# A change to a kernel

A Trainium2 kernel in raw Bass. Each change is traced through the code before it is run; then its result is given, and at the end why.

## The inputs

From the reference program:

~~~python
kernel_name = 'mk_gnn_ffn_d2_gnn_r8_4d6b20'
~~~

The reference program's inputs, by name, type and shape:

~~~text
x: float32 [1250, 512]
src: int32 [21250]
dst: int32 [21250]
L0_gnn_W: float32 [512, 512]
L0_gnn_b: float32 [512]
L0_gnn_gamma: float32 [512]
L0_gnn_beta: float32 [512]
L0_ffn_Wq: float32 [512, 1024]
L0_ffn_bq: float32 [1024]
L0_ffn_keys: float32 [8, 2, 256, 64]
L0_ffn_w_down: float32 [65536, 512]
L0_ffn_w_up: float32 [65536, 512]
L1_gnn_W: float32 [512, 512]
L1_gnn_b: float32 [512]
L1_ffn_W: float32 [8, 512, 512]
~~~

## The kernel

This version passes the check below. Parts that the changes do not touch are left out, as marked.

~~~python
from contextlib import ExitStack
import numpy as np
import concourse.bass as bass
from concourse import mybir
F32 = mybir.dt.float32
F16 = mybir.dt.float16
I32 = mybir.dt.int32
I16 = mybir.dt.int16
U32 = mybir.dt.uint32
ALU = mybir.AluOpType
ACT = mybir.ActivationFunctionType
AX = mybir.AxisListType
P = 128
N = 1250
D = 512
E = 21250
NT = -(-N // P)
NPAD = NT * P
LAST = N - (NT - 1) * P
FT = D // P
H = 8
NK = 256
HK = H * 8
EPS = 1e-5
SPAN = 2 * P
NS = -(-E // SPAN)
TAIL = E - (NS - 1) * SPAN
NO_NODE = 4096
FAR = 1000.0
NOWHERE = 8192.0
EVEN = (NS - 1) // 16 * 16
LAST_EVEN = LAST // 16 * 16
WIN = 32
NW = NPAD // WIN
CODES = NT * WIN
FIXED = 2
KEYS = 2 * (NS + FIXED)
BLOCK = 44
TABLE = 4 * BLOCK
CHUNKS = [(0, 512), (512, 512), (1024, N - 1024)]
SPANS = [(0, 256), (256, 256), (512, 256), (768, 256), (1024, N - 1024)]
PARTS = [(c0, n, o) for c0, n in SPANS for o in range(FT)]
EARLY = (len(SPANS) - 1) * FT
HALVES = {9 + i: (i // 2, i % 2) for i in range(2 * EARLY)}
PART_AFTER = {w: p for w, (p, half) in HALVES.items() if half}
TILES_OF = [2, 4, 6, 8, NT]
ORDER = ["x0", "x1", "x2", "x3", "x4", "w0", "x5", "w1", "x6", "hist", "w2", "degs", "x7", "w3", "x8", "w4", "x9", "w5"]
SUMMED = {"x2": (0, 2), "x3": (2, 4), "w0": (4, 6), "w1": (6, 8), "x6": (8, NT)}
LATE = 8
BATCH = 8
BITS = 7
DEGREES = [(0, 512, 20), (512, 512, 36), (1024, NPAD - 1024, NW)]
FOUR_BANKS = 10
GS = 2
SHARES = 2
COPIED_AHEAD = 2
NG = HK // GS
RING = 10
SPARE = P - LAST
HELD = -(-LAST // SPARE)
WIDTH = -(-HK // (HELD + 1))
OWN = HELD * WIDTH
GUESTS = HK - OWN
NG_LAST = OWN // GS
GROUPS = (NT - 1) * NG + NG_LAST
DB = 4
BINS = 8
ROW = D + 3
ID0 = 2000.0
EARLY_TILES, XR, PER_ROUND = 7, 7, 3
LATE_AT = XR - PER_ROUND
MOST = (NPAD + BINS * (P - 1)) // P
FIRST_ROUND = 1
ROUNDS = FIRST_ROUND + -(-(MOST - EARLY_TILES) // PER_ROUND)
# ... lines 75 to 81 stand in the diff
WIDE = [(0, 512), (512, 512), (1024, NPAD - 1024)]
NU = NT
class Places:
    def __init__(self, y_stats, y_inv, y_norm, y_copy, y_keep, queries, q_lag, scores, s_lag, m_lag, sums):
        self.y_stats, self.y_root, self.y_inv, self.y_norm, self.y_flip = y_stats, y_stats, y_inv, y_norm, y_norm
        self.y_copy, self.y_keep = y_copy, y_keep
        self.queries, self.q_copy = queries, [q + q_lag for q in queries]
        self.scores = scores
        self.s_copy = [s + s_lag for s in scores]
        self.maxes = [s + s_lag + m_lag for s in scores]
        self.finds = [s + s_lag + m_lag + 1 for s in scores]
        self.sums, self.best, self.place, self.codes = sums, sums + 1, sums + 2, sums + 3
        self.match, self.rows, self.index, self.exps, self.softmax = sums + 4, sums + 5, sums + 6, sums + 5, sums + 11
STEADY = Places(-36, -32, -32, -28, 2, [8 * c - 28 for c in range(4)], 4, [4 * h - 24 for h in range(H)], 4, 3, 13)
LATER = {2 + 3 * i: 4 + i for i in range(NT - 4)}
W1_MEANS, W1_CENTRED, LATER_ADD = NG + 3, NG + 6, 3
FIRST = Places(-6, -4, -3, -1, 1, [0, 2, 6, 8], 1, [2 * h + 2 for h in range(H)], 1, 1, 19)
FINAL = Places(-36, -32, -32, -28, 2, [8 * c - 28 for c in range(4)], 4, [4 * h - 24 for h in range(H)], 4, 3, 13)
FINAL.codes, FINAL.match, FINAL.rows, FINAL.index = 15, 16, 16, 17
TABLES, ROUTES, ROUTED, HOSTS, LAST_HOST = 1, 4, 7, 12, 28
GATHER, GATHERED, WEIGHT, WEIGHTED = 18, 20, 25, 27
SECOND = Places(-28, -23, -21, -18, 2, [-16, -12, -8, -4], 4, [2 * h - 8 for h in range(H)], 3, 2, 14)
def at_search(i, g):
    return [(i + a, FINAL if i + a == NT - 1 else (None, FIRST, SECOND, STEADY)[min(i + a, 3)], g - NG * (a - 1)) for a in (1, 2, 3) if i + a < NT and (a < 3 or i + a > 2)]
def groups_of(i):
    return NG if i < NT - 1 else NG_LAST
class AfterTile:
    def __init__(self, i):
        self.add, self.flip, self.stats, self.root, self.copy, self.inv = (9, 10, 10, 11, 12, 14) if i < NT - 1 else (8, 9, 9, 10, 11, 12)
        self.times = [14, 15, 16, 17] if i < NT - 1 else [12, 12, 13, 13]
        self.keep = 20 if i < NT - 1 else 14
UNIT_TILES = [(0, 1), (2, 3), (4, 5), (6, 7), (8, 9)]
PAIRED = 4
TWO_BANKS = (PAIRED - 1) * NU + 4
UNIT_MM, UNIT_ADD, WIDEN = {}, {}, {}
for p_ in range(PAIRED):
    step_, add_ = (5, 6) if p_ < PAIRED - 1 else (3, 4)
    for u_ in range(NU):
        m_ = (2 * p_ + 2) * NG + 22 + step_ * u_
        UNIT_MM[m_], UNIT_ADD[m_ + add_] = p_ * NU + u_, p_ * NU + u_
        if u_ % 4 == 0:
            WIDEN[m_ - 3] = 3 * p_ + u_ // 4
SCALED = {(2 * PAIRED) * NG + 28 + 3 * u_: u_ for u_ in range(NU)}
BEGUN = {(NT - 1) * NG + 21 + u_: u_ for u_ in range(5)}
for q_ in range(3):
    WIDEN[(NT - 1) * NG + (15, 19, 21)[q_]] = 3 * PAIRED + q_
LAST_WIDE = 3 * (PAIRED + 1)
def widened(k, q, s, n):
    if q == LAST_WIDE - 1:
        return k.qT[:, s * 256:s * 256 + n]
    at = q % 2 * 1024 + s * 512
    return k.wide[:, at:at + n]
def units_through(q):
    return q // 3 * NU + (4, 8, NU)[q % 3]
def part_of(m):
    return (m + 2) % 3
class Net:
    pass
def lay_out(nc, ctx, k):
    def sb(name, cols, dt=F32, rows=P):
        return ctx.enter_context(nc.sbuf_tensor(name, [rows, cols], dt))
    k.AT = sb("AT", NT * NPAD)
    k.x = sb("x", NT * D)
    k.big = sb("big", 16 * 1024)
    k.outT = sb("outT", FT * NPAD)
    k.front = sb("front", 11 * 1024)
    k.qk = k.front[:, 0:6144]
    k.y = k.front[:, 6144:6656]
    k.wide = k.front[:, 6656:8704]
    k.yT = k.front[:, 8704:9216]
    k.qT = k.front[:, 9216:9728]
    k.gt = k.front[:, 9728:10240]
    k.h1bc = k.front[:, 10240:11264]
    k.back = sb("back", 2560)
    k.sca = k.back[:, 0:512]
    k.diag = k.back[:, 512:1536]
    k.pick = k.back[:, 1536:2560]
    k.b1 = k.qk[:, 4 * D:5 * D]
    k.xw = k.big[:, 0:5120]
    k.xT = k.big[:, 5120:10240]
# ... lines 162 to 203 left out
    k.both = k.wq[:, (1 + HELD) * P:(1 + 2 * HELD) * P].rearrange("p (h c) -> p h c", c=P)
# ... lines 205 to 212 left out
    k.upper = k.y[:, 0:P]
    k.ones1 = k.y[:, P:2 * P]
# ... lines 215 to 275 left out
    k.sel = piece(96, NT * BINS)
    k.rank = piece(176, NT * BINS)
    k.cnt = [piece(256 + n * BINS, BINS) for n in range(len(BATCHES) - 1)]
# ... lines 279 to 309 left out
    k.RK = [banks[4], banks[1]]
    k.Q = banks[1]
    k.S = k.acc[1][:, 0:1024].rearrange("p (c n) -> p c n", c=2)
# ... lines 313 to 320 left out
    k.F = [k.tr[0][:, :], banks[2], banks[0], banks[3], banks[5], k.tr[1][:, :]]
# ... lines 322 to 326 left out
def program(nc, x_d, xt_d, src_d, dst_d, w0t_d, par_d, wq_d, keys_d, wdu_d, w1_d, b1_d, we_d, out_d):
    k = Net()
    with ExitStack() as ctx:
# ... lines 330 to 387 left out
        k.scaled = sem("scaled")
# ... lines 389 to 453 left out
        k.rank_psum = sem("rank_psum")
        k.pos_ready = sem("pos_ready")
# ... lines 456 to 543 left out
def pool_program(pool, k):
# ... lines 545 to 634 left out
    pool.memset(k.upper, 0.0)
    pool.memset(k.ones1, 1.0)
# ... lines 637 to 639 left out
    pool.affine_select(out=k.upper, in_=k.upper, compare_op=ALU.is_ge, fill=1.0, base=0,
# ... lines 641 to 649 left out
    for n, (a, b) in enumerate(BATCHES):
        pool.wait_ge(k.pos_ready, n + 1)
# ... lines 652 to 683 left out
def act_program(act, k):
# ... lines 685 to 688 left out
    def codes_of(table, bank):
        return act.activation(table[:, 0:2 * NS].rearrange("p (q b) -> p b q", b=2),
                              bank[:, 0:2 * NS].rearrange("p (b q) -> p b q", b=2), copy).then_inc(k.edgeT_done, 1)
# ... lines 692 to 929 left out
    for a, b in BATCHES:
# ... lines 931 to 953 left out
def dve_program(dve, k):
# ... lines 955 to 1074 left out
    def scaled_part(p):
# ... lines 1076 to 1079 left out
        dve.tensor_tensor(k.outT[:, o * NPAD + c0:o * NPAD + c0 + n], k.banks[2 + p % 4][:, 0:n], k.dinvB[:, c0:c0 + n],
                          ALU.mult).then_inc(k.scaled, 1)
# ... lines 1082 to 1207 left out
    def add_unit(n):
        piece = k.agg1[:, n % NU * D:(n % NU + 1) * D]
        bank = k.G[n % 2 if n >= TWO_BANKS else 0]
        dve.wait_ge(k.g_ready, n + 1)
        if n < NU:
            dve.tensor_copy(piece, bank).then_inc(k.g_used, 1)
        else:
            dve.tensor_tensor(piece, piece, bank, ALU.add).then_inc(k.g_used, 1)
# ... lines 1216 to 1351 left out
        both = k.sc[h // 2 % 2]
# ... lines 1353 to 1376 left out
        t2 = k.top[:, HK + at:HK + at + n].rearrange("p (h b) -> p h b", h=hh).unsqueeze(2).to_broadcast(shape)
        dve.tensor_tensor(every.rearrange("p (h a b) -> p h a b", h=hh, a=8), t1, t2, ALU.add)
        rows_of = k.topf[:, 2 * at:2 * (at + n)]
        dve.tensor_copy(rows_of.rearrange("p (c j) -> p c j", c=2),
                        k.topi[:, :].rearrange("p (c j) -> p c j", c=2)[:, :, heads])
        dve.drain()
        for h in range(b * hh, (b + 1) * hh):
            dve.max(k.best[:, h * 8:h * 8 + 8], k.all[:, h * 64:(h + 1) * 64])
        dve.drain()
        for h in range(b * hh, (b + 1) * hh):
            dve.max_index(k.pos[:, h * 8:h * 8 + 8], k.best[:, h * 8:h * 8 + 8], k.all[:, h * 64:(h + 1) * 64])
        dve.drain()
        places = slice(2 * at, 2 * (at + n))
        dve.tensor_scalar(k.posab[:, 2 * at:2 * at + n], k.pos[:, heads], 3, None, ALU.logical_shift_right)
        dve.tensor_scalar(k.posab[:, 2 * at + n:2 * (at + n)], k.pos[:, heads], 7, None, ALU.bitwise_and)
        dve.drain()
        dve.tensor_copy(k.posf[:, places], k.posab[:, places])
        dve.drain()
        marked = k.pickh[:, 8 * 2 * at:8 * 2 * (at + n)]
        dve.tensor_tensor(marked.rearrange("p (j a) -> p j a", a=8),
                          k.posf[:, places].unsqueeze(2).to_broadcast([P, 2 * n, 8]),
                          k.iota8h[:, :].unsqueeze(1).to_broadcast([P, 2 * n, 8]), ALU.is_equal)
        dve.drain()
        marked4 = marked.rearrange("p (h j a) -> p h j a", h=2 * hh, a=8)
        dve.tensor_tensor(marked4, marked4, rows_of.rearrange("p (h a) -> p h a", a=8).unsqueeze(2)
                          .to_broadcast([P, 2 * hh, 8, 8]), ALU.mult)
        dve.drain()
        dve.tensor_reduce(k.iab[:, places], marked.rearrange("p (j a) -> p j a", a=8), AX.X, ALU.add)
        dve.drain()
        dve.scalar_tensor_tensor(k.idx[0][:, heads], k.iab[:, 2 * at:2 * at + n], float(NK),
                                 k.iab[:, 2 * at + n:2 * (at + n)], ALU.mult, ALU.add).then_inc(k.idx_ready, 1)
    y_stats(0)
    y_inv(0)
    for i in range(1, 4):
        add_gelu(i)
    for b in range(SHARES):
        first_pair(4 * b)
        first_pair(4 * b + 2)
        first_part(b)
    sums_of = k.best[:, :].rearrange("p (h a) -> p h a", a=8)
    dve.tensor_tensor(k.sm[:, :].rearrange("p (h a) -> p h a", a=8), sums_of,
                      sums_of[:, :, 0:1].to_broadcast([P, H, 8]), ALU.subtract).then_inc(k.exp_in, 1)
    dve.sem_inc(k.sc_ready, H // 2)
    softmax(0)
    dve.wait_ge(k.degosq_ready, 1)
    dve.reciprocal(k.dri[:, 2 * NT:3 * NT], k.dsq[:, 2 * NT:3 * NT])
    dve.drain()
    for g in range(FIRST.y_stats, 0):
        search_step(1, FIRST, g)
    for i in range(NT):
        tile(i)
    lt8 = k.lt8.rearrange("p (a b) -> p a b", a=BINS)
    dve.tensor_tensor(lt8, k.iota8[:, :].unsqueeze(1).to_broadcast([P, BINS, BINS]),
                      k.iota8[:, :].unsqueeze(2).to_broadcast([P, BINS, BINS]), ALU.is_lt)
    x_add(NT - 1)
    x_stats(NT - 1)
    x_inv(NT - 1)
    dve.drain()
    def row_scales(n):
        a, b = BATCHES[n]
        dve.wait_ge(k.sd4_ready, n + 1)
        inv = k.zxv[:, a:b, D:D + 1]
        less_mean = k.mv[:, a:b].unsqueeze(2)
        dve.reciprocal(inv, k.rs[:, a:b].unsqueeze(2))
        dve.tensor_tensor(k.z0[:, a:b].unsqueeze(2), k.zxv[:, a:b, 0:1], less_mean, ALU.add)
        dve.drain()
        dve.tensor_tensor(k.z0[:, a:b].unsqueeze(2), k.z0[:, a:b].unsqueeze(2), inv, ALU.mult)
        dve.tensor_tensor(k.zxv[:, a:b, D + 1:D + 2], less_mean, inv, ALU.mult)
        dve.drain()
    def binned(a, b, firsts):
        gtb = k.gtb.rearrange("p (t b) -> p t b", t=NT)[:, a:b, :]
        dve.tensor_tensor(gtb, k.bins[:, :].unsqueeze(1).to_broadcast([P, b - a, BINS - 1]),
                          firsts.to_broadcast([P, b - a, BINS - 1]), ALU.is_lt)
        dve.drain()
        dve.tensor_reduce(k.mem[:, a:b], gtb, AX.X, ALU.add)
        dve.drain()
        dve.tensor_tensor(k.sel.rearrange("p (t b) -> p t b", t=NT)[:, a:b, :],
                          k.iota8[:, :].unsqueeze(1).to_broadcast([P, b - a, BINS]),
                          k.mem[:, a:b].unsqueeze(2).to_broadcast([P, b - a, BINS]), ALU.is_equal).then_inc(k.sel_ready, 1)
    def placed(n):
# ... lines 1457 to 1463 stand in the diff
        if n == 0:
            dve.wait_ge(k.ids_ready, 1)
        dve.scalar_tensor_tensor(k.posi[:, a:b], k.mem[:, a:b], float(NT * P), k.posn[:, a:b], ALU.mult, ALU.add)
        dve.drain().then_inc(k.pos_ready, 1)
    def scaled(n):
        a, b = BATCHES[n]
        row_scales(n)
        binned(a, b, k.z0[:, a:b].unsqueeze(2))
        if b < NT:
            dve.drain()
            dve.tensor_reduce(k.cnt[n], k.sel[:, 0:b * BINS].rearrange("p (t b) -> p b t", b=BINS), AX.X,
                              ALU.add).then_inc(k.counted, 1)
    for t in range(NT):
        if t == NT - 1:
            dve.wait_ge(k.wide_ready, LAST_WIDE)
        dve.wait_ge(k.g1_ready, t + 1)
        dve.wait_ge(k.xb_ready, t + 1)
        dve.scalar_tensor_tensor(k.zx[t][:, 0:D], k.F[t % 6], k.dri[:, NT + t:NT + t + 1],
                                 k.x[:, t * D:(t + 1) * D], ALU.mult, ALU.add,
                                 accum_out=k.rsum[:, t:t + 1]).then_inc(k.x3_done, 1)
        if t in SCALES_AFTER:
# ... lines 1485 to 1492 stand in the diff
    dve.tensor_tensor(cmp_, k.RK[1][:, 0:BINS].unsqueeze(2).to_broadcast([P, BINS, NT]),
                      k.thr[:, :].unsqueeze(1).to_broadcast([P, BINS, NT]), ALU.is_gt)
    dve.drain()
    dve.tensor_reduce(k.tiles, cmp_, AX.X, ALU.add)
    dve.drain()
    dve.tensor_tensor(lt8, lt8, k.tiles.unsqueeze(1).to_broadcast([P, BINS, BINS]), ALU.mult)
    dve.drain()
    dve.tensor_reduce(k.base, lt8, AX.X, ALU.add)
    dve.drain()
    cmps = k.cmps.rearrange("p (m b) -> p m b", m=SLOTS)
    dve.tensor_tensor(cmps, k.base.unsqueeze(1).to_broadcast([P, SLOTS, BINS]),
                      k.iotas.unsqueeze(2).to_broadcast([P, SLOTS, BINS]), ALU.is_le)
    dve.drain()
    dve.tensor_reduce(k.binf, cmps, AX.X, ALU.add)
    dve.drain()
    dve.tensor_tensor(cmps, cmps, k.base.unsqueeze(1).to_broadcast([P, SLOTS, BINS]), ALU.mult)
    dve.tensor_scalar(k.bini, k.binf, -1.0, None, ALU.add)
    dve.scalar_tensor_tensor(k.at, k.binf, float(NT), k.iotas, ALU.mult, ALU.add)
    dve.drain()
    dve.tensor_reduce(k.begins, cmps, AX.X, ALU.max)
    dve.drain()
    dve.scalar_tensor_tensor(k.ati, k.at, -float(NT), k.begins, ALU.add, ALU.subtract)
    dve.drain().then_inc(k.places_ready, 1)
    dve.tensor_tensor(k.used, k.base[:, BINS - 1:BINS], k.tiles[:, BINS - 1:BINS], ALU.add)
    dve.drain()
    dve.tensor_scalar(k.less, k.used, -float(EARLY_TILES + PER_ROUND), None, ALU.add)
    dve.drain()
    dve.tensor_scalar(k.begun, k.iota8[:, 0:ROUNDS - FEWEST], float(PER_ROUND), k.less, ALU.mult, ALU.is_lt)
    dve.drain()
    dve.tensor_reduce(k.fullf, k.begun, AX.X, ALU.add)
    dve.drain()
    dve.tensor_scalar(k.rounds, k.fullf, float(FEWEST), None, ALU.add)
    dve.drain().then_inc(k.rounds_ready, 1)
    def finish(m, part, r, stored):
        if stored is not None:
            dve.wait_ge(k.stored[r], stored)
        dve.wait_ge(k.e_ready, m + 1)
        dve.tensor_scalar(k.oid[r], k.xb[r][:, D + 2:ROW], -1.0, ID0, ALU.mult, ALU.add)
        dve.tensor_tensor(k.ob[r], k.xb[r][:, 0:D], k.E[part], ALU.add)
        dve.drain().then_inc(k.x4_done, 1)
    for m in range(2):
        dve.wait_ge(k.loaded[m], 16)
        dve.tensor_scalar(k.zn[part_of(m)], k.xb[m][:, 0:D], k.xb[m][:, D:D + 1], k.xb[m][:, D + 1:D + 2], ALU.mult,
                          ALU.add).then_inc(k.zn_ready, 1)
    rounds = dve.value_load(k.rounds[0:1, 0:1], min_val=FEWEST, max_val=ROUNDS)
    for m in range(EARLY_TILES):
        finish(m, part_of(m), m, None)
    with dve.Fori(FIRST_ROUND, rounds) as q:
        for i in range(PER_ROUND):
            finish(q * PER_ROUND + (LATE_AT + i), i, LATE_AT + i, q * 16)
def pe_program(pe, k):
    ident = k.ident[:, :]
    pe.wait_ge(k.consts, 1)
    def flip_codes(bank, codes):
        for b in range(2):
            ins = pe.transpose(bank[:, b * NS:(b + 1) * NS], codes[:, b * P:(b + 1) * P],
                               k.ident[0:NS, 0:NS])
        return ins
    pe.wait_ge(k.codes_ready, 1)
    flip_codes(k.banks[4], k.emf[:, SPAN:2 * SPAN])
    flip_codes(k.tr[1], k.emf[:, 0:SPAN]).then_inc(k.edgeT_ready, 1)
    pe.matmul(k.banks[3], k.ident[0:NS, :], k.emf[:, 0:D], start=True, stop=True)
    def weight_sums(rows):
        for f in rows:
            ins = pe.matmul(k.banks[2], k.ones, k.w0[:, f * D:(f + 1) * D], start=(f == 0), stop=(f == FT - 1))
        return ins
    pe.wait_ge(k.w_in, 16)
    weight_sums(range(2))
    pe.wait_ge(k.codes_ready, 2)
    flip_codes(k.tr[0], k.code[:, SPAN:2 * SPAN])
    flip_codes(k.banks[5], k.code[:, 0:SPAN]).then_inc(k.edgeT_ready, 1)
    for c in range(2):
        ins = pe.transpose(k.acc[0][0:NW, c * NS:(c + 1) * NS], k.ov[:, (2 + c) * NW:(3 + c) * NW],
                           k.ident[0:NS, 0:NS])
    ins.then_inc(k.lowT_ready, 1)
    weight_sums(range(2, FT)).then_inc(k.wsum_psum, 1)
    pe.wait_ge(k.bounds_ready, 1)
    pe.matmul(k.banks[1][0:1, 0:NW], k.lh[:, 0:1], k.ident[0:NW, 0:NW], start=True, stop=True).then_inc(k.row_ready, 1)
    def weighted(t):
        if t == 0:
# ... lines 1573 to 1633 left out
    def part(p, tiles):
        c0, n, o = PARTS[p]
        if tiles[0] == 0:
# ... lines 1637 to 1640 left out
            if p >= 4:
                pe.wait_ge(k.scaled, p - 3)
# ... lines 1643 to 1680 left out
    def flip_gelu(i, bank, rows):
        for o in rows:
            ins = pe.transpose(bank[:, o * P:(o + 1) * P], k.outT[:, o * NPAD + i * P:o * NPAD + (i + 1) * P], ident)
        return ins
    def unread(bank, rows, times):
        for _ in range(times):
            pe.matmul(bank, ident, rows, start=True, stop=True)
    pe.wait_ge(k.wq_in, 16)
    pe.wait_ge(k.keys_in, 16)
    unread(k.YT, k.wq[:, 0:D], 2)
# ... lines 1691 to 1693 left out
    unread(k.YT, k.wq[:, 0:D], 1)
# ... lines 1695 to 1737 left out
        ins = pe.matmul(k.TK[i % 2], k.g[i % 3][:, f * P:(f + 1) * P], k.w1[f], start=(f == 0), stop=(f == FT - 1))
        if f == FT - 1:
            ins.then_inc(k.g_psum, 1)
    def add_up(bank, j, t, begin, end):
# ... lines 1742 to 1744 left out
        return pe.matmul(bank, counts[:, t % 4 * P:(t % 4 + 1) * P], k.g[j % 3], start=begin, stop=end)
    def unit(n):
# ... lines 1747 to 1753 left out
        bank = k.G[n % 2 if n >= TWO_BANKS else 0]
        add_up(bank, 2 * (n // NU), n % NU, True, False)
        add_up(bank, 2 * (n // NU) + 1, n % NU, False, True).then_inc(k.g_ready, 1)
    def begin_rows(t):
# ... lines 1758 to 1761 left out
        add_up(k.F[t % 6], NT - 2, t, True, False)
# ... lines 1763 to 1791 left out
    def last_step(g):
        if g == ROUTES:
            route()
        if g == HOSTS:
            host_y(range(HELD - 1))
        if g == GATHER:
            host_rows()
        if g == WEIGHT:
            host_weights()
        if g == LAST_HOST:
            pe.wait_ge(k.weights_kept, 1)
            host_y(range(HELD - 1, HELD))
    def search_step(i, at, g):
        if g == at.y_flip:
            flip_y(i)
        if g in at.queries:
            queries(i, at.queries.index(g))
        if g in at.scores:
            scores(i, at.scores.index(g))
    def tile(i):
        for g in range(groups_of(i)):
            for j, at, place in at_search(i, g):
                search_step(j, at, place)
            n = i * NG + g
            if n == W1_MEANS:
                w1_means()
            if n in LATER:
                if n == 2:
                    pe.wait_ge(k.gelu_done, 8)
                pe.wait_ge(k.x1_done, LATER[n])
                flip_gelu(LATER[n], k.TK[1], range(FT)).then_inc(k.tk_ready, 1)
            if i == 1 and g == 0:
                pe.wait_ge(k.x1_done, NT)
            if i and g == AfterTile(i).flip:
                flip_x2(i - 1)
            if i:
                for f in range(FT):
                    if AfterTile(i).times[f] == g:
                        times_w1(i - 1, f)
            if i >= 2 and g == 0:
                pe.wait_ge(k.g_kept, i - 1)
            if i == NT - 2:
                last_step(g)
            if n in UNIT_MM:
                unit(UNIT_MM[n])
            if n in BEGUN:
                begin_rows(BEGUN[n])
            pe.wait_ge(k.diag_ready, n + 1)
            for s in range(GS):
                row = k.slot[(n % RING) * GS + s][:, D:2 * D]
                c = ((n % DB) * GS + s) * P
                ins = pe.matmul(k.O[i % 2], k.diag[:, c:c + P], row,
                                start=(g == 0 and s == 0), stop=(g == groups_of(i) - 1 and s == GS - 1))
            ins.then_inc(k.grp_done, 1)
    pe.sem_inc(k.grp_done, RING)
    def first_scores(h):
        pe.wait_ge(k.qT_done, h + 1)
        if h == 1:
            pe.wait_ge(k.x1_done, 4)
        elif h % 2:
            pe.wait_ge(k.topk_done, h - 1)
        elif h:
            pe.wait_ge(k.sc_ready, h // 2)
        for c in range(2):
            half = slice(64 * c, 64 * c + 64)
            ins = pe.matmul(k.S1[c] if h % 2 else k.S[:, c, 0:NK], k.qT[half, (h % 4) * P:(h % 4 + 1) * P],
                            k.keys[half, h * NK:(h + 1) * NK], start=True, stop=True)
        ins.then_inc(k.s_ready, 1)
    unread(k.YT, k.wq[:, 0:D], 2)
    flip_y(0)
    for c in range(4):
        queries(0, c)
        first_scores(2 * c)
        first_scores(2 * c + 1)
    for g in range(FIRST.y_flip, 0):
        search_step(1, FIRST, g)
    for i in range(NT):
        tile(i)
    flip_x2(NT - 1)
    for f in range(FT):
# ... lines 1872 to 1888 stand in the diff
    def totals():
        pe.matmul(k.RK[1][:, 0:BINS], k.ones1, k.cnt[-1], start=True, stop=False)
        for t in range(*BATCHES[-1]):
            ins = pe.matmul(k.RK[1][:, 0:BINS], k.ones1, k.sel[:, t * BINS:(t + 1) * BINS], start=False, stop=(t == NT - 1))
        ins.then_inc(k.rank_psum, 1)
    for t in range(NT):
        if t >= len(BEGUN):
            begin_rows(t)
        if t == 6:
            ranks(0)
        if t == NT - 1:
            ranks(1)
        if t == 0:
            pe.wait_ge(k.g_kept, NT)
        add_up(k.F[t % 6], NT - 1, t, False, True).then_inc(k.g1_ready, 1)
# ... lines 1904 to 1909 stand in the diff
    def flip_z(m, part):
        pe.wait_ge(k.zn_ready, m + 1)
        for f in range(FT):
            ins = pe.transpose(k.ZB[part][:, f * P:(f + 1) * P], k.zn[part][:, f * P:(f + 1) * P], ident)
        ins.then_inc(k.zt_ready, 1)
    def times_expert(part, b, f):
        return pe.matmul(k.E[part], k.zT[part][:, f * P:(f + 1) * P],
                         k.big[:, bass.ds(b * (FT * D) + f * D, D)], start=(f == 0), stop=(f == FT - 1))
    def expert(m, part, freed, then):
        at = k.bini[0:1, m:m + 1] if isinstance(m, int) else k.bini[0:1, bass.ds(m, 1)]
        b = pe.value_load(at, min_val=0, max_val=BINS - 1)
        pe.wait_ge(k.zT_done, m + 1)
        if freed is not None:
            pe.wait_ge(k.x4_done, freed)
        times_expert(part, b, 0)
        times_expert(part, b, 1)
        if then is not None:
            flip_z(*then)
        times_expert(part, b, 2)
        times_expert(part, b, 3).then_inc(k.e_ready, 1)
    pe.wait_ge(k.places_ready, 1)
    flip_z(0, part_of(0))
    unread(k.F[5], k.g[(NT - 1) % 3], 1)
    for m in range(EARLY_TILES - 1):
        expert(m, part_of(m), m - 2 if m >= 3 else None, (m + 1, part_of(m + 1)))
    pe.wait_ge(k.rounds_ready, 1)
    rounds = pe.value_load(k.rounds[0:1, 0:1], min_val=FEWEST, max_val=ROUNDS)
    with pe.Fori(FIRST_ROUND, rounds) as q:
        for i in range(PER_ROUND):
            m = q * PER_ROUND + (LATE_AT + i)
            expert(q * PER_ROUND + (3 + i), (i + 2) % 3, q * PER_ROUND + (1 + i), (m, i))
    expert(pe.snap(rounds * PER_ROUND + 3), 2, pe.snap(rounds * PER_ROUND + 1), None)
def kernel(**inputs):
    import concourse.bacc as _bacc
    from concourse.bass_utils import run_bass_kernel_spmd as _run
    a = {n: np.asarray(v) for n, v in inputs.items()}
    def cols(v):
        return v.reshape(-1, P).T
    arrays = {
        "in_x": a["x"], "in_xt": a["x"].T, "in_src": a["src"], "in_dst": a["dst"],
        "in_w0t": a["L0_gnn_W"].T,
        "in_par": np.concatenate([cols(a["L0_gnn_b"]), cols(a["L0_gnn_gamma"]), cols(a["L0_gnn_beta"]),
                                  cols(a["L0_gnn_beta"]), cols(a["L0_ffn_bq"])], axis=1),
        "in_wq": a["L0_ffn_Wq"],
        "in_keys": a["L0_ffn_keys"].transpose(1, 3, 0, 2).reshape(P, H * NK),
        "in_wdu": np.concatenate([a["L0_ffn_w_down"], a["L0_ffn_w_up"]], axis=1),
        "in_w1": a["L1_gnn_W"], "in_b1": a["L1_gnn_b"], "in_we": a["L1_ffn_W"],
    }
    arrays = {n: np.ascontiguousarray(v) for n, v in arrays.items()}
    nc = _bacc.Bacc("TRN2", target_bir_lowering=False, num_devices=1, dynamic_dma_scratch_size=8192)
    args = [nc.dram_tensor(n, v.shape, mybir.dt.from_np(v.dtype), kind="ExternalInput").ap()
            for n, v in arrays.items()]
    args.append(nc.dram_tensor("out", (N, D), F32, kind="ExternalOutput").ap())
    program(nc, *args)
    r = _run(nc, [arrays], core_ids=[0])
    return r.results[0]["out"]
~~~

## The check

Each version is built for the chip and then run in the instruction-level simulator with its race detector on. The run must end, and the outputs must be finite and agree with the reference within bounds. A version can fail by a data race, a semaphore race, a deadlock, NaN or inf, wrong values, a read of memory that it has not written, or a refusal by the build. The simulator fills memory that was never written with NaN and refuses most reads of bytes that still belong to an earlier tile.

## Change 1, to the kernel above

~~~diff
--- before.py
+++ after.py
@@ -75,7 +75,7 @@
 FEWEST = FIRST_ROUND + -(-(NT - EARLY_TILES) // PER_ROUND)
 SLOTS = EARLY_TILES + (ROUNDS - FIRST_ROUND) * PER_ROUND
 PLACES = BINS * NT + PER_ROUND
-BATCHES = [(0, 4), (4, 7), (7, NT)]
+BATCHES = [(0, 4), (4, 7), (7, NT - 1), (NT - 1, NT)]
 SCALES_AFTER = {4: 0, 7: 1}
 PLACED_AFTER = {5: 0, 8: 1}
 CLEARS = -(-PLACES * ROW // NPAD)
@@ -1457,7 +1457,7 @@
         a, b = BATCHES[n]
         rank = k.rank[:, a * BINS:b * BINS]
         dve.wait_ge(k.rank_psum, n + 1)
-        dve.tensor_tensor(rank, k.RK[0][:, a * BINS:b * BINS], k.sel[:, a * BINS:b * BINS], ALU.mult)
+        dve.tensor_tensor(rank, (k.F[4] if n == 3 else k.RK[0])[:, a * BINS:b * BINS], k.sel[:, a * BINS:b * BINS], ALU.mult)
         dve.drain()
         dve.tensor_reduce(k.posn[:, a:b], rank.rearrange("p (t b) -> p t b", b=BINS), AX.X, ALU.add)
         dve.drain()
@@ -1485,8 +1485,10 @@
             scaled(SCALES_AFTER[t])
         if t in PLACED_AFTER:
             placed(PLACED_AFTER[t])
-    scaled(len(BATCHES) - 1)
-    placed(len(BATCHES) - 1)
+    scaled(2)
+    scaled(3)
+    placed(2)
+    placed(3)
     dve.wait_ge(k.e_consts, 1)
     dve.wait_ge(k.rank_psum, len(BATCHES) + 1)
     cmp_ = k.cmp.rearrange("p (b m) -> p b m", b=BINS)
@@ -1872,17 +1874,20 @@
         times_w1(NT - 1, f)
     def ranks(n):
         a, b = BATCHES[n]
+        bank = k.F[4] if n == 3 else k.RK[0]
         if n:
-            pe.wait_ge(k.pos_ready, n)
+            if n < 3:
+                pe.wait_ge(k.pos_ready, n)
             pe.wait_ge(k.counted, n)
-            pe.matmul(k.RK[0][:, a * BINS:b * BINS].rearrange("p (t b) -> p t b", b=BINS), k.ones1,
+            pe.matmul(bank[:, a * BINS:b * BINS].rearrange("p (t b) -> p t b", b=BINS), k.ones1,
                       k.cnt[n - 1].unsqueeze(1).to_broadcast([P, b - a, BINS]), start=True, stop=False)
         else:
             pe.wait_ge(k.e_consts, 1)
         pe.wait_ge(k.sel_ready, n + 1)
-        pe.matmul(k.RK[0][:, a * BINS:b * BINS], k.upper, k.sel[:, a * BINS:b * BINS], start=(n == 0), stop=False)
+        ins = pe.matmul(bank[:, a * BINS:b * BINS], k.upper, k.sel[:, a * BINS:b * BINS], start=(n == 0),
+                        stop=(b == a + 1))
         for t in range(a, b - 1):
-            ins = pe.matmul(k.RK[0][:, (t + 1) * BINS:b * BINS].rearrange("p (t b) -> p t b", b=BINS), k.ones1,
+            ins = pe.matmul(bank[:, (t + 1) * BINS:b * BINS].rearrange("p (t b) -> p t b", b=BINS), k.ones1,
                             k.sel[:, t * BINS:(t + 1) * BINS].unsqueeze(1).to_broadcast([P, b - 1 - t, BINS]),
                             start=False, stop=(t == b - 2))
         ins.then_inc(k.rank_psum, 1)
@@ -1904,6 +1909,8 @@
     pe.wait_ge(k.x3_done, 6)
     unread(k.F[5], k.g[(NT - 1) % 3], 2)
     ranks(2)
+    unread(k.F[5], k.g[(NT - 1) % 3], 1)
+    ranks(3)
     totals()
     unread(k.F[5], k.g[(NT - 1) % 3], 8)
     pe.wait_ge(k.we_in, 16 * BINS)
~~~

### Trace

1. Hunks in order.
 - Constants: `BATCHES` goes from three ranges to `(0,4) (4,7) (7,9) (9,10)`. `len(BATCHES)` is 4, so `k.cnt` has three pieces, at 256, 264 and 272.
 - `placed`: batch 3 reads `k.F[4]` (`banks[5]`), the others `k.RK[0]` (`banks[4]`).
 - DVE tail: `scaled(2)`, `scaled(3)`, `placed(2)`, `placed(3)` replace one pair.
 - `ranks`: bank choice, no `pos_ready` wait for n = 3, and `stop=(b == a + 1)` on the upper matmul, whose handle becomes `ins`.
 - PE tail: an extra `unread` on `F[5]` (`tr[1]`) and `ranks(3)` before `totals()`.

2. Are all batch indices consistent? NT = ceil(1250/128) = 10. `SCALES_AFTER` covers 0 and 1 at t = 4 and 7; `PLACED_AFTER` covers 0 and 1 at t = 5 and 8; the tail handles 2 and 3. `scaled(n)` emits `cnt[n]` when `b < NT`: n = 0, 1, 2 with b = 4, 7, 9. For n = 3, b = 10, so `cnt[3]`, which does not exist, is never touched. Three pieces match three writes.

3. Semaphore values. `sel_ready` rises once per `binned`, so to 4; `counted` to 3. `ranks(3)` waits `counted >= 3` and `sel_ready >= 4`; both are reached in `scaled(2)` and `scaled(3)`, before DVE's first wait on `rank_psum >= 3`. `rank_psum` gets one per `ranks`, so 4, and one from `totals`, so 5. DVE waits `len(BATCHES) + 1` = 5. These agree.

4. Can PE and DVE block each other? PE finishes t = 9, issuing `g1_ready` 10 after `ranks(1)`, which needs `pos_ready` 1, `counted` 1 and `sel_ready` 2. DVE gives those at t = 5 and t = 4/7, needing only `g1_ready` up to 8, which precedes `ranks(1)` in PE order. Then DVE completes t = 8 with `placed(1)`, needing `rank_psum` 2, and t = 9. `ranks(2)` waits `pos_ready >= 2`, from `placed(1)`, and `sel_ready` 3 and `counted` 2. `ranks(3)` then needs only the two `scaled` calls. With the old order `scaled(2), placed(2), scaled(3)` nothing would overlap; with the new order DVE never waits on PE between the two `scaled` calls. The one remaining wait there is `sd4_ready`, 3 then 4, from ACT's `for a, b in BATCHES`, which has four trips now. Its body is left out; its loop header at least follows the new list.

5. Matmuls of `ranks(3)`: a = 9, b = 10. First: `F[4][:, 72:80]` as [P,1,8], `k.ones1` by `cnt[2]` broadcast to [P,1,8], start True, stop False. Then `k.upper` by `sel[:,72:80]`, start False, stop `10 == 10` True. `range(9, 9)` is empty, so `ins` remains the upper matmul and carries the increment. Without the renamed `ins =`, that name would have been unbound; it is bound. The group adds the count of tiles 0..8 to the strict rank within tile 9, the value the old three-tile group gave for tile 9.

6. `ranks(2)`: a = 7, b = 9. `cnt[1]` broadcast over [P,2,8] into columns 56:72 with start True; upper over 56:72, stop False; loop t = 7 writes 64:72, stop `7 == 7` True. The group is closed by its last matmul, which holds the increment. The start clears written bits over the bank, not data, and batch 1 was already read through `pos_ready` 2.

7. Does removing the `pos_ready` wait for n = 3 expose a PSUM bank? The Trainium skill's PSUM page says two engines on one bank and quadrant collide even at disjoint columns. DVE `placed(2)` reads `banks[4]` while PE may run `ranks(3)`. `ranks(3)` writes `banks[5]`, a separate entry. PE's extra `unread` writes `tr[1]`, and `totals` writes `banks[1]`. DVE's `placed(3)` reads `banks[5]` after `rank_psum >= 4`, when PE has moved to `banks[1]` and `tr[1]`. No shared bank.

8. Was `F[4]` still in use? `k.F[t % 6]` with t = 0..9 gives index 4 only at t = 4. DVE reads it in the `zx[4]` instruction, whose increment makes `x3_done` 5. PE executed `pe.wait_ge(k.x3_done, 6)` before `ranks(2)`. That covers index 4, and index 5 for the added `unread`. Tiles 6..9 use indices 0..3.

 Later use of `banks[5]`, perhaps by `ZB` or `E` (their lines are left out), begins with `flip_z(0, ...)` after `pe.wait_ge(k.places_ready, 1)`. DVE raises that after both `placed` calls, so its read of `F[4]` is over.

9. DVE hazards in the new order. After `scaled(2)` the count reduce is in flight, reading `sel[:,0:72]`; `scaled(3)` writes column ranges of tile 9 in `rs`, `mv`, `z0`, `gtb`, `mem`, `sel`, none shared. Inside `binned` each producer is followed by `dve.drain()`. `placed(2)` multiplies into `rank[:,56:72]` from `sel[:,56:72]`, written before `scaled(3)`'s drains. `placed(3)` reads `sel[:,72:80]` and `mem[:,9:10]`, behind `placed(2)`'s drains. The multiply has one PSUM input and one SBUF input, as the skill permits.

10. `totals`: `k.cnt[-1]` is now `cnt[2]`, the sum over tiles 0..8, and the loop `range(9, 10)` adds tile 9, stop at t = 9. The bin totals are complete. `cnt[2]` is ready by `counted >= 3`, waited in `ranks(3)` ahead on the same engine; `sel` tile 9 by `sel_ready >= 4`.

11. Does `cnt[2]`, columns 272..280, overlap a later piece? The pieces after it are left out, so no overlap is shown. `sel` ends at 176, `rank` at 256, `cnt[1]` at 272.

12. Pool's loop `for n, (a, b) in enumerate(BATCHES)` waits `pos_ready >= n + 1`; four drains supply four. `posi[:, a:b]` is complete at each drain, and `row_scales` wrote the row extras before. Bodies of this and ACT's loop are left out.

13. One-tile shapes: `posn[:, 9:10]`, `rank` viewed as [P,1,8] and `gtb[:, 9:10, :]` are ordinary size-1 dims.

14. Weighing: no printed line shows a fault. The riskiest access is `ranks(3)` writing `F[4]` without a `pos_ready` wait; the separate bank and `pe.wait_ge(k.x3_done, 6)` close it. The remaining doubt is the hidden piece layout at 272 and the hidden loop bodies. The forecast is that it passes.

Verdict before the run: it passes the check (chance of passing: 80 in 100).

### Result

The version passed the check.

## Why change 1 passed

A near version failed with a data race:

~~~text
PsumBankConflict: PSUM bank conflict (core 0): DVE READ(acc0) and the earlier PE WRITE(acc0) both use PSUM bank 1, partitions 0-31, and nothing orders them: the earlier instruction is PE instruction #1973 and engine DVE is only synchronized with PE instructions through #1971.
Prior Instruction I-18328 :  PE Matmult out=[dt.float32@acc0_set+512:[[1536, 128], [1, 8]]] in=[dt.float32@back_set+1704:[[2560, 128], [1, 8]], dt.float32@front_set+6272:[[11264, 128], [1, 128]]] start_tensor_calc=False stop_tensor_calc=True tile_size=(128, 128) tile_position=(0, 0)  update:S[rank_psum]++1
[cut]
~~~

From that version to this one:

~~~diff
--- before.py
+++ after.py
@@ -1458,5 +1458,5 @@
         rank = k.rank[:, a * BINS:b * BINS]
         dve.wait_ge(k.rank_psum, n + 1)
-        dve.tensor_tensor(rank, k.RK[n // 3][:, a * BINS:b * BINS], k.sel[:, a * BINS:b * BINS], ALU.mult)
+        dve.tensor_tensor(rank, (k.F[4] if n == 3 else k.RK[0])[:, a * BINS:b * BINS], k.sel[:, a * BINS:b * BINS], ALU.mult)
         dve.drain()
         dve.tensor_reduce(k.posn[:, a:b], rank.rearrange("p (t b) -> p t b", b=BINS), AX.X, ALU.add)
@@ -1875,5 +1875,5 @@
     def ranks(n):
         a, b = BATCHES[n]
-        bank = k.RK[n // 3]
+        bank = k.F[4] if n == 3 else k.RK[0]
         if n:
             if n < 3:
~~~

The weakest place is the bank that batch 3 uses. Right after `ranks(3)`, PE issues `totals()`, which writes `k.RK[1][:, 0:BINS]`, that is `banks[1]`. `totals()` waits for nothing from `placed(3)`. DVE's `placed(3)` reads its bank once `rank_psum` reaches 4, so the two can overlap.

In this version `bank = k.F[4] if n == 3 else k.RK[0]`, and the matching read in `placed`, put batch 3 in `banks[5]`, apart from both `banks[4]` and `banks[1]`. `pe.wait_ge(k.x3_done, 6)` has already freed `F[4]`, last used by tile 4.

In the near version, `k.RK[n // 3]` gave `k.RK[1]` for n = 3. The message's earlier write, PE #1973, takes `ones1` (front 6144 + 128 = 6272) and back column 1704. With `sel` starting at 1536 + 96 = 1632, that is `sel` column 72, tile 9, so it is the last matmul of `totals()`. DVE was synchronized only through #1971, likely the upper matmul of `ranks(3)`. The columns, 0:8 and 72:80, are disjoint; the bank is the same. The deciding rule, from the PSUM skill page and enforced in the message, is that unordered accesses by two engines to one bank and quadrant conflict.

The base kernel has no batch 3 and reads ranks only from `k.RK[0]`, with `totals()` alone in `k.RK[1]`.

On a chip. No chip run of this version is shown, and a pass in the simulator leaves that open.

The trace in hindsight. Step 7 decided it: it applied the bank rule, placed `totals()` in `banks[1]` and the `placed(3)` read in `banks[5]`, which is exactly the separation that the near version lacked. Step 8 closed the reuse of `F[4]`.

Step 4 has a false aside: "the old order `scaled(2), placed(2), scaled(3)`". The old tail was only `scaled(len(BATCHES) - 1)` and `placed(len(BATCHES) - 1)`, with n = 2; no `scaled(3)` existed. Nothing rests on it. The same step says that DVE needs "only `g1_ready` up to 8"; of PE's signals `placed(0)` at t = 5 also waits for `rank_psum` 1, which `ranks(0)` gives at t = 6, before `ranks(1)` in PE order, so the conclusion stands.

Step 9 lists `rs` and `mv` among what `scaled(3)` writes. `row_scales` only reads them; it writes `z0` and two columns of `zxv`, in tile 9's own range. The step also says that inside `binned` each producer is followed by a drain. The last one, the write of `sel`, is not, and for n = 3 `scaled` adds none; the drains of `placed(2)` stand between that write and the read in `placed(3)`, as the step says later.

Steps 4, 11 and 12 leaned on left-out ACT and Pool loop bodies and the piece layout at 272. The pass settles these doubts for the simulated run.

To carry over. When a result group is split and its PE work runs ahead of the DVE read, list what PE writes next and compare whole PSUM banks per quadrant, not columns.
